# A change to a kernel

A Trainium2 kernel in raw Bass. Each change is traced through the code before it is run; then its result is given, and at the end why.

## The inputs

From the reference program:

~~~python
kernel_name = 'mk_gnn_resnorm_d1_gnn_r8_773865'
_drawn_inputs = setup_inputs
def setup_inputs(seed: int=0):
    np.random.seed(seed)
    _w = jnp.asarray
    def _rec_inputs():
        import jax
        import jax.numpy as jnp
        _gk = jax.random.key(seed)
        x = -0.0003713 + 1 * jax.random.normal(jax.random.fold_in(_gk, 1), (12500, 256), jnp.float32)
        src = jax.random.randint(jax.random.fold_in(_gk, 2), (200000,), 0, 12500, jnp.int32)
        dst = jax.random.randint(jax.random.fold_in(_gk, 3), (200000,), 0, 12500, jnp.int32)
        _o = jnp.argsort(dst, stable=True)
        src = src[_o]
        dst = dst[_o]
        edge_weight = jax.random.uniform(jax.random.fold_in(_gk, 12), (200000,), jnp.float32, 0.0, 0.999998)
        return (x, src, dst, edge_weight)
    x, src, dst, edge_weight = _rec_inputs()
    def _L0_gnn_setup():
        import jax, jax.numpy as jnp
        import numpy as np
        N_NODES = 6250
        N_EDGES = 100000
        IN_DIM, HID_DIM, OUT_DIM, N_HEADS = (256, 256, 64, 4)
        ATT_DIM = OUT_DIM * 2 + 1
        key = jax.random.key(seed)
        ks = jax.random.split(key, 8)
        s = 0.05
        return {'x': jax.random.normal(ks[0], (N_NODES, IN_DIM), dtype=jnp.float32), 'idx': jax.random.randint(ks[1], (2, N_EDGES), 0, N_NODES, dtype=jnp.int32), 'elem': jax.random.uniform(ks[2], (N_EDGES,), dtype=jnp.float32), 'W1': jax.random.normal(ks[3], (N_HEADS, IN_DIM, HID_DIM), dtype=jnp.float32) * s, 'b1': jnp.zeros((N_HEADS, HID_DIM), jnp.float32), 'W2': jax.random.normal(ks[4], (N_HEADS, HID_DIM, OUT_DIM), dtype=jnp.float32) * s, 'b2': jnp.zeros((N_HEADS, OUT_DIM), jnp.float32), 'A1': jax.random.normal(ks[5], (N_HEADS, ATT_DIM, ATT_DIM), dtype=jnp.float32) * s, 'ab1': jnp.zeros((N_HEADS, ATT_DIM), jnp.float32), 'A2': jax.random.normal(ks[6], (N_HEADS, ATT_DIM, 1), dtype=jnp.float32) * s, 'ab2': jnp.zeros((N_HEADS, 1), jnp.float32)}
    _L0_gnn_all = _L0_gnn_setup()
    _L0_gnn_in = {k: v for k, v in _L0_gnn_all.items() if k in ('W1', 'b1', 'W2', 'b2', 'A1', 'ab1', 'A2', 'ab2')}
    del _L0_gnn_all
    return {'x': x, 'src': src, 'dst': dst, 'edge_weight': edge_weight, 'L0_gnn_W1': _L0_gnn_in['W1'], 'L0_gnn_b1': _L0_gnn_in['b1'], 'L0_gnn_W2': _L0_gnn_in['W2'], 'L0_gnn_b2': _L0_gnn_in['b2'], 'L0_gnn_A1': _L0_gnn_in['A1'], 'L0_gnn_ab1': _L0_gnn_in['ab1'], 'L0_gnn_A2': _L0_gnn_in['A2'], 'L0_gnn_ab2': _L0_gnn_in['ab2']}
def setup_inputs(seed=0):
    import zlib
    import numpy as np
    out = dict(_drawn_inputs(seed))
    spreads = {'L0_gnn_b1': (0.0, 0.1),
     'L0_gnn_b2': (0.0, 0.1),
     'L0_gnn_ab1': (0.0, 0.8),
     'L0_gnn_ab2': (0.0, 2.0)}
    factors = {'edge_weight': 8.0, 'L0_gnn_A1': 8.0, 'L0_gnn_A2': 8.0}
    for name, (base, spread) in spreads.items():
        noise = np.random.default_rng([zlib.crc32(name.encode()), seed]).standard_normal(out[name].shape)
        drawn = base * np.exp(spread * noise) if base else spread * noise
        out[name] = jnp.asarray(drawn.astype(out[name].dtype))
    for name, factor in factors.items():
        out[name] = (out[name] * factor).astype(out[name].dtype)
    return out
~~~

## The kernel

This version passes the check below. Parts that the changes do not touch are left out, as marked.

~~~python
from contextlib import ExitStack
import concourse.bass as bass
from concourse import mybir
ALU = mybir.AluOpType
ACT = mybir.ActivationFunctionType
F32 = mybir.dt.float32
I32 = mybir.dt.int32
BF16 = mybir.dt.bfloat16
AX_X = mybir.AxisListType.X
def gnn_layer(nc, x, src, dst, weight, W1, b1, W2, b2, A1, ab1, A2, ab2, out):
    N, D = x.shape
    E = src.shape[0]
    H, _, HID = W1.shape
    DO = W2.shape[2]
    AT = 2 * DO + 1
    P = 128
    WN = 125
    W = N // WN
    GROUPS = W // 4
    EP = 125
    EC = E // EP
    CPI = EC // GROUPS
    SUBS = 4
    LOT = CPI // SUBS
    CH = 4
    CHUNKS = LOT // CH
    assert N == WN * W and E == EP * EC and CPI * GROUPS == EC and CHUNKS * CH * SUBS == CPI
    ZW = H * AT
    HF = DO + 1
    QW = ZW + H * HF
    HALF = 2 * AT
    SB = 4
    RING = 16
    SPB = RING // SB
    NT = (E + W * (P - 1)) // P
    NT = -(-NT // RING) * RING
    NSB = NT // SB
    BODIES = NT // RING
    KC = D // P
    MC = H * HID // P
    NG = 4 * WN
    HI, LO = 16, 8
    HCOL = P // HI
    HB = 32
    assert HI <= W <= HI * LO and EC % (2 * HB) == 0
    EPS = 1e-5
    LOW = -1e30
    qf_table = nc.dram_tensor("qf_table", (N, QW), F32, kind="Internal").ap()
    p_table = nc.dram_tensor("p_table", (N, 3 * ZW), BF16, kind="Internal").ap()
    records = nc.dram_tensor("records", (P * NT, 4), F32, kind="Internal").ap()
    shift_rows = nc.dram_tensor("shift_rows", (NSB, H), F32, kind="Internal").ap()
    ctx = ExitStack()
    with ctx:
        def sb(name, shape, dt=F32):
            return ctx.enter_context(nc.sbuf_tensor(name, shape, dt))
        def sem(name):
            return ctx.enter_context(nc.semaphore(name))
# ... lines 58 to 64 left out
        before = sb("before", [P, P], BF16)
# ... lines 66 to 78 left out
        shift = sb("shift", [P, SPB, H])
# ... lines 80 to 85 left out
        win_pack = sb("win_pack", [1, NSB], I32)
        psum = ctx.enter_context(nc.psum_tensor("psum", [P, 8, 512], F32))
# ... lines 88 to 91 left out
        def carve(n):
            used[0] += n
            return acc[:, used[0] - n:used[0]]
# ... lines 95 to 125 left out
        def carve_z(n):
            used_z[0] += n
            return z[:, used_z[0] - n:used_z[0]]
# ... lines 129 to 151 left out
        z_t = z[:, :].rearrange("p (t n) -> p t n", t=RING)
# ... lines 153 to 171 left out
        s_passed = sem("s_passed")
# ... lines 173 to 200 left out
        s_start = sem("s_start")
        s_win = [sem(f"s_win{n}") for n in range(2)]
        s_win_ready = sem("s_win_ready")
        s_rec = sem("s_rec")
        s_onehot = sem("s_onehot")
        s_oht_mm = sem("s_oht_mm")
        s_oht = sem("s_oht")
        s_z_mm = sem("s_z_mm")
        s_z_ev = sem("s_z_ev")
        s_z_zero = sem("s_z_zero")
        s_gather = [sem(f"s_gather{n}") for n in range(RING)]
        s_dot = sem("s_dot")
        s_e_bias = sem("s_e_bias")
        s_e_leaky = sem("s_e_leaky")
        s_bias_mask = sem("s_bias_mask")
        s_head_max = sem("s_head_max")
        s_drop = sem("s_drop")
        s_decay = sem("s_decay")
        s_decayed = sem("s_decayed")
        s_shift_all = sem("s_shift_all")
        s_tmax = sem("s_tmax")
        s_tmax_t = sem("s_tmax_t")
        s_diag = sem("s_diag")
        s_max_b = sem("s_max_b")
        s_shift = sem("s_shift")
        s_esh = sem("s_esh")
        s_w = sem("s_w")
        s_wf = sem("s_wf")
        s_wf_last = sem("s_wf_last")
        s_agg = sem("s_agg")
        s_acc = sem("s_acc")
        s_c_x = [sem(f"s_c_x{n}") for n in range(2)]
        s_c_shifts = sem("s_c_shifts")
        s_c_const = sem("s_c_const")
        s_c_last = sem("s_c_last")
        s_c_diff = sem("s_c_diff")
        s_c_exp = sem("s_c_exp")
        s_c_onehot = sem("s_c_onehot")
# ... lines 239 to 250 left out
        CG = 5
        CGROUPS = W // CG
        CR = 4
        SC = next(NSB // n for n in range(1, NSB) if NSB % n == 0 and NSB // n <= P)
        KS = NSB // SC
        assert CGROUPS * CG == W and CGROUPS % CR == 0
        used_c = [0, 0]
        def carve_c(n, arena):
            used_c[arena] += n
            return (z, rec_all)[arena][:, used_c[arena] - n:used_c[arena]]
# ... lines 261 to 281 left out
        N_W = 16 * (KC + MC + 2 * H + 5 + 2)
        N_EDGE = 13
        N_PARTS = 7
        N_TAB_STEPS = 15
        N_EMPTY = -(-NT * 4 // (SB * 4 * 16))
        N_TAB = -(-NT // 512)
        def live(i, k, off):
            return not isinstance(i, int) or 0 <= i * SPB + k + off < NSB
        def since(eng, semaphore, count):
            if not (isinstance(count, int) and count <= 0):
                eng.wait_ge(semaphore, count)
        def loop(eng, n, body):
            body(0)
            with eng.Fori(1, n) as g:
                body(g)
        def group_at(g):
            return slice(g, g + 1) if isinstance(g, int) else bass.ds(g, 1)
        def live_c(i, k, off):
            return not isinstance(i, int) or 0 <= i * CR + k + off < CGROUPS
        def finish_pipeline(eng, step):
            for k in range(CR):
                step(0, k)
            with eng.Fori(1, CGROUPS // CR) as i:
                for k in range(CR):
                    step(i, k)
            step(CGROUPS // CR, 0)
            step(CGROUPS // CR, 1)
        def win_at(pack, j):
            return nc.s_assert_within((pack // (1 << 7 * j)) % 128 if j else pack % 128, 0, W - 1,
                                      skip_runtime_bounds_check_because="the table is clipped at W - 1")
        def pipeline(eng, step):
            step(-1, 2)
            step(-1, 3)
            for k in range(SPB):
                step(0, k)
            with eng.Fori(1, BODIES - 1) as i:
                for k in range(SPB):
                    step(i, k)
            for k in range(SPB):
                step(BODIES - 1, k)
            step(BODIES, 0)
            step(BODIES, 1)
        @block.sync
        def _(sp):
            sp.dma_start(src_i[0:EP, :], src.rearrange("(p c) -> p c", p=EP)).then_inc(s_edges, 16)
            sp.dma_start(weight_f[0:EP, :], weight.rearrange("(p c) -> p c", p=EP)).then_inc(s_edges, 16)
            sp.dma_start(dst_i[0:EP, :], dst.rearrange("(p c) -> p c", p=EP)).then_inc(s_edges, 16)
            for k in range(KC):
                sp.dma_start(w1_s[:, k, :, :], W1[:, k * P:(k + 1) * P, :].rearrange("h p n -> p h n")).then_inc(s_weights, 16)
            sp.wait_ge(s_const, 2)
            for m in range(MC):
                h, c = m // (HID // P), m % (HID // P)
                sp.dma_start(w2_s[:, m, (h % 2) * DO:(h % 2 + 1) * DO], W2[h, c * P:(c + 1) * P, :]).then_inc(s_weights, 16)
            for h in range(H):
                for u in range(2):
                    sp.dma_start(ad_s[(h % 2) * DO:(h % 2 + 1) * DO, h // 2, u, (h % 2) * AT:(h % 2 + 1) * AT],
                                 A1[h, u * DO:(u + 1) * DO, :]).then_inc(s_weights, 16)
            sp.dma_start(ab1_b, ab1.rearrange("(a h) n -> a (h n)", a=1).to_broadcast([P, ZW])).then_inc(s_weights, 16)
            sp.dma_start(a2_b[:, :], A2.rearrange("(a h) n b -> a (h n b)", a=1).to_broadcast([P, ZW])).then_inc(s_weights, 16)
            sp.dma_start(ab2_b[:, :], ab2.rearrange("(a h) n -> a (h n)", a=1).to_broadcast([P, H])).then_inc(s_weights, 16)
            sp.dma_start(a_row[0:1, :], A1[:, 2 * DO, :].rearrange("(a h) n -> a h n", a=1)).then_inc(s_weights, 16)
            sp.dma_start(b1_s, b1.rearrange("h (c p) -> p (h c)", p=P), allow_slow_non_contiguous=True).then_inc(s_weights, 16)
            for q in range(2):
# ... lines 345 to 347 left out
            EW = SB * 4 * 16
# ... lines 349 to 355 left out
            def load_x(g):
                since(sp, s_xt_mm, g)
                sp.dma_start(x_rows[0:WN, :, :], x_g[group_at(g), :, :, :].rearrange("a p w n -> (a p) w n")).then_inc(s_x, 16)
            def store(g):
                for w in range(4):
                    sp.wait_ge(s_p_lo, g * 4 + w + 1)
                    sp.dma_start(p_g[group_at(g), w, :, :].rearrange("a p n -> (a p) n"), p_out[0:WN, w % 2, :]).then_inc(s_p_st[w % 2], 16)
                    sp.wait_ge(s_q_ev, g * 4 + w + 1)
                    sp.wait_ge(s_t_ev, g * 4 + w + 1)
                    sp.dma_start(qf_g[group_at(g), w, :, :].rearrange("a p n -> (a p) n"), qf_out[0:WN, w % 2, :]).then_inc(s_qf_st[w % 2], 16)
            def group(g):
                load_x(g + 1)
                store(g)
# ... lines 369 to 375 left out
            for slot in range(2):
                for r in range(3):
                    sp.dma_start(p_win[WN + r:WN + r + 1, slot, :], a_parts[0:1, :]).then_inc(s_a_rows, 16)
            sp.wait_ge(s_a_rows, 16 * 6)
            sp.wait_ge(s_tab_step, N_TAB_STEPS)
# ... lines 381 to 388 left out
            with sp.Fori(0, W // 2) as g:
                for v in range(2):
                    done = sp.value_load(end_prev[0:1, bass.ds(g * 2 + v, 1)], min_val=1, max_val=NT + 1)
                    sp.wait_ge(s_z_mm, done)
                    sp.dma_start(p_win[0:WN, v, :], p_w[bass.ds(g, 1), v, :, :].rearrange("a p n -> (a p) n")).then_inc(s_win[v], 16)
                    sp.wait_ge(s_win[v], g * 16 + 16)
                    sp.sem_inc(s_win_ready, 1)
            x_c = x.rearrange("(g w p) n -> g p w n", w=CG, p=WN)
            sp.wait_ge(s_acc, NT)
            sp.wait_ge(s_shift_all, NSB)
            sp.dma_start(shift_rows.rearrange("(a s) h -> a (s h)", a=1), shift_flat[0:1, :]).then_inc(s_c_shifts, 16)
            sp.wait_ge(s_c_shifts, 16)
            sp.dma_start(c_shift[0:SC, :, :], shift_rows.rearrange("(k s) h -> s k h", s=SC),
                         allow_slow_non_contiguous=True).then_inc(s_c_shifts, 16)
            def load(i, k):
                if live_c(i, k, 0):
                    g = i * CR + k
                    since(sp, s_c_add, g - 1)
                    sp.dma_start(c_x[0:WN, k % 2, :, :], x_c[group_at(g), :, :, :].rearrange("a p w n -> (a p) w n")).then_inc(s_c_x[k % 2], 16)
# ... lines 408 to 411 left out
        def _(pool):
# ... lines 413 to 443 left out
            R = rec_src[0:EP, :].rearrange("p (c n) -> p c n", n=4)
            RB = rec_src[0:EP, :].bitcast(BF16).rearrange("p (c n) -> p c n", n=8)
# ... lines 446 to 461 left out
            def scatter(g):
                for s in range(SUBS):
                    pool.wait_ge(s_at, g * 2 * SUBS + 2 * s + 2)
                    pool.sem_inc(s_passed, 1)
                    for c in range(LOT):
                        pool.indirect_dma_start(
                            out=records, out_offset=bass.IndirectOffsetOnAxis(ap=pos_at[0:EP, s, c:c + 1], axis=0),
                            in_=rec_out[0:EP, s, 4 * c:4 * c + 4], in_offset=None, compute_op=ALU.bypass).then_inc(s_scat[s], 16)
            loop(pool, GROUPS, scatter)
            pool.wait_ge(s_start, 1)
            rec_b = rec[:, :, :].bitcast(BF16)
            def step(i, k):
                def tile(off, j):
                    return i * RING + (k + off) * SB + j
                def take_records():
                    o = (k + 2) % SPB * SB
                    if isinstance(i, int) and (i, k) == (0, 2):
                        pool.wait_ge(s_rec_all, 16)
                    if live(i, k, -2):
                        pool.wait_ge(s_tmax, i * SPB + k - 1)
                    pool.tensor_copy(rec[:, o:o + SB, :], rec_words[:, bass.ds(tile(2, 0), SB), :]).then_inc(s_rec, 1)
                    pool.wait_ge(s_rec, i * SPB + k + 3)
                    pool.tensor_tensor(bias_mask[:, o:o + SB, :], ab2_b[:, :].unsqueeze(1).to_broadcast([P, SB, H]),
                                       rec_b[:, o:o + SB, 5:6].to_broadcast([P, SB, H]), ALU.add).then_inc(s_bias_mask, 1)
                def keep_shift():
                    pool.wait_ge(s_shift, i * SPB + (k - 1))
                    pool.sem_inc(s_passed, 1)
                    pool.tensor_copy(shift_all[:, bass.ds(i * SPB + (k - 2), 1), :].rearrange("p a h -> p (a h)"),
                                     shift[:, (k - 2) % SPB, :]).then_inc(s_shift_all, 1)
                def gather(j):
                    slot = ((k + 1) * SB + j) % RING
                    if j == 0:
                        pool.wait_ge(s_rec, i * SPB + k + 2)
                    if live(i, k, -3):
                        pool.wait_ge(s_agg, tile(-3, j) + 1)
                    pool.sem_inc(s_passed, 1)
                    pool.memset(z_t[:, slot, ZW:QW], 0.0).then_inc(s_z_zero, 1)
                    pool.wait_ge(s_z_zero, tile(1, j) + 1)
                    pool.wait_ge(s_z_ev, tile(1, j) + 1)
                    pool.sem_inc(s_passed, 1)
                    pool.indirect_dma_start(
                        out=z_t[:, slot, :], out_offset=None, in_=qf_table,
                        in_offset=bass.IndirectOffsetOnAxis(ap=rec[:, slot, 3:4].bitcast(I32), axis=0),
                        compute_op=ALU.add).then_inc(s_gather[slot], 16)
                def weight_last():
                    zf = z_t[:, ((k - 1) * SB + SB - 1) % RING, ZW:QW].rearrange("p (h f) -> p h f", f=HF)
                    pool.wait_ge(s_w, i * SPB + k)
                    pool.sem_inc(s_passed, 1)
                    pool.tensor_tensor(zf[:, :, 0:DO], zf[:, :, 0:DO], zf[:, :, DO:HF].to_broadcast([P, H, DO]), ALU.mult)\
                        .then_inc(s_wf_last, 1)
                if live(i, k, 2):
                    take_records()
                if live(i, k, 1):
                    gather(0)
                if live(i, k, -2):
                    keep_shift()
                if live(i, k, 1):
                    gather(1)
                if live(i, k, -1):
                    weight_last()
                if live(i, k, 1):
                    gather(2)
                if live(i, k, 1):
                    gather(3)
            pipeline(pool, step)
            pool.wait_ge(s_acc, NT)
            pool.wait_ge(s_shift_all, NSB)
            pool.memset(c_eps, EPS).then_inc(s_c_const, 1)
            pool.iota(c_id, [[SC, KS]], base=0, channel_multiplier=1, allow_small_or_imprecise_dtypes=True).then_inc(s_c_const, 1)
            def add_x(i, k):
                if live_c(i, k, 0):
                    g = i * CR + k
                    pool.wait_ge(s_c_y, g + 1)
                    pool.wait_ge(s_c_x[k % 2], i * (8 * CR) + (k // 2 + 1) * 16)
                    pool.sem_inc(s_passed, 1)
                    pool.tensor_tensor(c_y[0:WN, k, :, :], c_y[0:WN, k, :, :], c_x[0:WN, k % 2, :, :], ALU.add).then_inc(s_c_add, 1)
            finish_pipeline(pool, add_x)
        @block.tensor
        def _(pe):
# ... lines 541 to 543 left out
            def count_windows(g):
                for b in range(2):
                    pe.wait_ge(s_hist_oh, g * 2 + b + 1)
                    for c in range(0, HB, HCOL):
                        mm = pe.matmul(psum[:, 0, 0:HCOL * LO], hi_oh[0:EP, b, c:c + HCOL, :].rearrange("p c n -> p (c n)"),
                                       lo_oh[0:EP, b, c:c + HCOL, :].rearrange("p c n -> p (c n)"),
                                       start=False, stop=False, skip_group_check=True)
                    mm.then_inc(s_hist, 1)
# ... lines 552 to 557 left out
            def prefix(g, q):
                n = g * (CPI // CH) + q
                pe.wait_ge(s_oh, n + 1)
                since(pe, s_carry, n)
                o = psum[:, q % 2, :]
                for c in range(CH):
                    oh = win_oh[0:EP, q % 2, c, :]
                    pe.matmul(o[:, (c + 1) * W:(CH + 1) * W].rearrange("p (c w) -> p c w", w=W), ones_b[0:EP, :],
                              oh.unsqueeze(1).to_broadcast([EP, CH - c, W]), start=(c == 0), stop=False, skip_group_check=True)
                    mm = pe.matmul(o[:, c * W:(c + 1) * W], before[0:EP, :], oh, start=False, stop=(c == CH - 1),
                                   skip_group_check=True)
                mm.then_inc(s_count, 1)
            def hidden(g, m):
                since(pe, s_h_ev, g * MC + max(m - 1, 0))
                if m == 0:
                    pe.wait_ge(s_xt, g * KC + KC)
                    since(pe, s_q_ev, g * 4)
                h, c = m // (HID // P), m % (HID // P)
                for k in range(KC):
                    mm = pe.matmul(psum[:, 2 + m % 2, 0:NG], w1_s[:, k, h, c * P:(c + 1) * P], x_t[:, k, :],
                                   start=(k == 0), stop=(k == KC - 1))
                mm.then_inc(s_h_mm, 1)
            def feats(g, q):
                if q:
                    pe.wait_ge(s_f_ev, g * 2 + 1)
                for m in range(MC // 2 * q, MC // 2 * (q + 1)):
                    pe.wait_ge(s_h_ev, g * MC + m + 1)
                    mm = pe.matmul(psum[:, 4, 0:NG], w2_s[:, m, :], h_t[:, m, :], start=(m == MC // 2 * q),
                                   stop=(m == MC // 2 * (q + 1) - 1))
                mm.then_inc(s_f_mm, 1)
# ... lines 588 to 633 left out
            pe.sem_inc(s_z_mm, 1)
            def z_parts(t, slot, w):
                pe.wait_ge(s_win_ready, w + 1)
                for half in range(2):
                    for part in range(3):
                        mm = pe.matmul(psum[:, slot % 2 * 2 + half, 0:HALF], onehot_t[:, slot % (RING // 2), :],
                                       p_flat[:, bass.ds((w % 2) * (3 * ZW) + (part * ZW + half * HALF), HALF)],
                                       start=(part == 0), stop=(part == 2))
                mm.then_inc(s_z_mm, 1)
            def step(i, k):
                def tile(off, j):
                    return i * RING + (k + off) * SB + j
                def sum_up(off, j):
                    t, slot = tile(off, j), ((k + off) * SB + j) % RING
                    if j == SB - 1:
                        pe.wait_ge(s_wf_last, i * SPB + (k + off) + 1)
                    else:
                        pe.wait_ge(s_wf, (i * SPB + (k + off)) * (SB - 1) + (j + 1))
                    since(pe, s_acc, t - 1)
                    pe.matmul(psum[:, 4 + slot % 2, 0:H * HF], onehot[:, slot, :], z_t[:, slot, ZW:QW], start=True, stop=True)\
                      .then_inc(s_agg, 1)
                def hidden_src(j):
                    slot = ((k + 1) * SB + j) % RING
                    w = win_at(pack, j)
                    if j == 0:
                        pe.wait_ge(s_oht, i * SPB + k + 2)
                    since(pe, s_z_ev, tile(1, j) - 1)
                    z_parts(tile(1, j), slot, w)
                def turn():
                    pe.wait_ge(s_onehot, i * SPB + k + 3)
                    if live(i, k, 1):
                        pe.wait_ge(s_oht, i * SPB + k + 2)
                    for j in range(SB):
                        mm = pe.transpose(psum[:, 6, j * P:(j + 1) * P], onehot[:, ((k + 2) * SB + j) % RING, :], ident[:, :])
                    mm.then_inc(s_oht_mm, 1)
                def max_t():
                    pe.wait_ge(s_tmax, i * SPB + k)
                    pe.transpose(psum[0:H, 7, 0:P], tile_max[:, (k - 1) % SPB, :], ident[:, :]).then_inc(s_tmax_t, 1)
                def max_to_all():
                    pe.wait_ge(s_diag, i * SPB + k)
                    pe.matmul(psum[:, 7, P:P + H], ones_f[0:H, :], max_diag[:, (k - 1) % SPB, :], start=True, stop=True)\
                      .then_inc(s_max_b, 1)
                if live(i, k, 1):
                    pack = pe.value_load(win_pack[0:1, bass.ds(i * SPB + (k + 1), 1)], min_val=0, max_val=(1 << 28) - 1)
                if live(i, k, -2):
                    sum_up(-2, 1)
                if live(i, k, 1):
                    hidden_src(0)
                if live(i, k, -1):
                    max_t()
                if live(i, k, -2):
                    sum_up(-2, 2)
                if live(i, k, 1):
                    hidden_src(1)
                if live(i, k, -1):
                    max_to_all()
                if live(i, k, -2):
                    sum_up(-2, 3)
                if live(i, k, 1):
                    hidden_src(2)
                if live(i, k, -1):
                    sum_up(-1, 0)
                if live(i, k, 2):
                    turn()
                if live(i, k, 1):
                    hidden_src(3)
            pipeline(pe, step)
            pe.wait_ge(s_c_pick, KS)
            for k in range(KS):
                mm = pe.matmul(psum[:, 0, 0:W * H], ones_f[0:SC, :], c_pick[0:SC, k, :, :].rearrange("p w h -> p (w h)"),
                               start=(k == 0), stop=(k == KS - 1))
            mm.then_inc(s_c_factor, 1)
        @block.scalar
        def _(act):
            act.wait_ge(s_weights, N_W)
            def group(g):
                act.wait_ge(s_xt_mm, g + 1)
                since(act, s_h_mm, g * MC)
                for c in range(KC):
                    act.activation(x_t[:, c, :], psum[:, [7, 4][c], 0:NG], ACT.Copy).then_inc(s_xt, 1)
                since(act, s_f_mm, g * 2)
                for m in range(MC):
# ... lines 716 to 721 left out
                for w in range(4):
                    n = g * 4 + w
                    act.wait_ge(s_p_ev, n + 1)
                    since(act, s_p_st[w % 2], g * 32 + w // 2 * 16)
                    act.activation(p_out[0:WN, w % 2, 0:ZW], p_f[0:WN, :], ACT.Copy).then_inc(s_p_hi, 1)
                    act.wait_ge(s_q_mm, n + 1)
                    since(act, s_qf_st[w % 2], g * 32 + w // 2 * 16)
                    act.activation(qf_out[0:WN, w % 2, 0:ZW].rearrange("p (q n) -> p q n", q=2), psum[0:WN, 2:4, 0:HALF],
                                   ACT.Copy).then_inc(s_q_ev, 1)
                    act.wait_ge(s_p_rest, n + 1)
                    act.activation(p_out[0:WN, w % 2, ZW:2 * ZW], p_f[0:WN, :], ACT.Copy).then_inc(s_p_mid, 1)
            loop(act, GROUPS, group)
            act.wait_ge(s_start, 1)
            def step(i, k):
                def tile(off, j):
                    return i * RING + (k + off) * SB + j
                def weight(off, j):
                    slot = ((k + off) * SB + j) % RING
                    act.wait_ge(s_w, i * SPB + (k + off) + 1)
                    for h in range(H):
                        o = ZW + h * HF
                        op = act.activation(z_t[:, slot, o:o + DO], z_t[:, slot, o:o + DO], ACT.Copy, scale=z_t[:, slot, o + DO:o + HF])
                    op.then_inc(s_wf, 1)
                def take_hidden(j):
                    slot = ((k + 1) * SB + j) % RING
                    act.wait_ge(s_z_mm, tile(1, j) + 2)
                    if live(i, k, -3):
                        act.wait_ge(s_agg, tile(-3, j) + 1)
                    act.activation(z_t[:, slot, 0:ZW].rearrange("p (q n) -> p q n", q=2),
                                   psum[:, slot % 2 * 2:slot % 2 * 2 + 2, 0:HALF], ACT.Copy).then_inc(s_z_ev, 1)
                def exps():
                    o, kk = (k - 1) % SPB * SB, (k - 1) % SPB
                    act.wait_ge(s_esh, i * SPB + k)
                    act.activation(z_t[:, o:o + SB, ZW:QW].rearrange("p t (h f) -> p t h f", f=HF)[:, :, :, DO],
                                   e_sh[:, o:o + SB, :], ACT.Exp).then_inc(s_w, 1)
                    act.wait_ge(s_drop, i * SPB + k)
                    act.activation(decay[:, kk, :], drop[:, kk, :], ACT.Exp).then_inc(s_decay, 1)
                def take_turned():
                    o = k % 2 * SB
                    act.wait_ge(s_oht_mm, i * SPB + k + 3)
                    if live(i, k, 0):
                        act.wait_ge(s_z_mm, tile(0, SB - 1) + 2)
                    act.activation(onehot_t[:, o:o + SB, :].rearrange("p t n -> p (t n)"), psum[:, 6, :], ACT.Copy).then_inc(s_oht, 1)
                if live(i, k, -2):
                    weight(-2, 2)
                if live(i, k, 1):
                    take_hidden(0)
                if live(i, k, 1):
                    take_hidden(1)
                if live(i, k, -1):
                    exps()
                if live(i, k, -1):
                    weight(-1, 0)
                if live(i, k, 1):
                    take_hidden(2)
                if live(i, k, -1):
                    weight(-1, 1)
                if live(i, k, 2):
                    take_turned()
                if live(i, k, 1):
                    take_hidden(3)
            pipeline(act, step)
            act.wait_ge(s_c_diff, 1)
            act.activation(c_exp[0:SC], c_shift[0:SC], ACT.Exp).then_inc(s_c_exp, 1)
            act.wait_ge(s_c_const, 2)
            o_c = out.rearrange("(g w p) n -> g p w n", w=CG, p=WN)
            def scale(i, k):
                g = i * CR + k
                if live_c(i, k, -1):
                    b = (k - 1) % CR
# ... lines 792 to 805 left out
        def _(dve):
            R = rec_src[0:EP, :].rearrange("p (c n) -> p c n", n=4)
# ... lines 808 to 833 left out
            def edge_onehot(g, c, b):
                return dve.tensor_tensor(win_oh[0:EP, b, :, :],
                                         edge_win[0:EP, bass.ds(g * CPI + c, CH)].unsqueeze(2).to_broadcast([EP, CH, W]),
                                         iota_win[0:EP, :, :], ALU.is_equal)
            def count_windows(g):
                for b in range(2):
                    since(dve, s_hist, g * 2 + b)
                    for oh, digit, n in ((hi_oh, edge_hi, HI), (lo_oh, edge_lo, LO)):
                        op = dve.tensor_tensor(oh[0:EP, b, :, :],
                                               digit[0:EP, bass.ds((g * 2 + b) * HB, HB)].unsqueeze(2).to_broadcast([EP, HB, n]),
                                               iota_win[0:EP, 0:1, 0:n].to_broadcast([EP, HB, n]), ALU.is_equal)
                    op.then_inc(s_hist_oh, 1)
            loop(dve, EC // (2 * HB), count_windows)
            dve.wait_ge(s_hist, EC // HB + 1)
            dve.wait_ge(s_masks, 3 + HCOL)
            dve.tensor_tensor(by_col, psum[:, 0, 0:HCOL * LO].rearrange("p (c n) -> p c n", c=HCOL), same_col, ALU.mult).then_inc(s_fold, 1)
            dve.wait_ge(s_fold, 1)
            dve.tensor_reduce(by_lo, by_col.rearrange("p c n -> p n c"), AX_X, ALU.add).then_inc(s_fold, 1)
            dve.wait_ge(s_fold, 2)
            dve.tensor_tensor(by_hi, same_hi, by_lo.unsqueeze(1).to_broadcast([P, HI, LO]), ALU.mult).then_inc(s_fold, 1)
            dve.wait_ge(s_fold_mm, 1)
            dve.tensor_copy(counts[:, :], psum[:, 1, 0:W]).then_inc(s_base, 1)
            dve.wait_ge(s_base, 1)
            dve.tensor_scalar(sizes_i[:, :], counts[:, :], float(P - 1), None, ALU.add).then_inc(s_base, 1)
            dve.wait_ge(s_base, 2)
            dve.tensor_scalar(sizes_i[:, :], sizes_i[:, :], -P, None, ALU.bitwise_and).then_inc(s_base, 1)
            dve.wait_ge(s_base, 3)
            dve.tensor_copy(sizes[:, :], sizes_i[:, :]).then_inc(s_tab_step, 1)
            dve.wait_ge(s_tab_step, 1)
            dve.tensor_tensor_scan(ends[:, :], ones_f[:, 0:W], sizes[:, :], 0.0, ALU.mult, ALU.add).then_inc(s_base, 1)
            dve.wait_ge(s_base, 4)
            dve.tensor_tensor(count_t[:, 1, CH * W:(CH + 1) * W], ends[:, :], sizes[:, :], ALU.subtract).then_inc(s_tab_step, 1)
# ... lines 866 to 868 left out
            def picked(g, s, q):
                n = s * CHUNKS + q
                return g * (SUBS * (CHUNKS + 3)) + (n + 1 + n // CHUNKS * 3)
            def sort_onehot(g, s, q):
                n = g * (CPI // CH) + s * CHUNKS + q
                since(dve, s_count, n)
                since(dve, s_pos, picked(g, s, q - 2))
                edge_onehot(g, s * LOT + q * CH, q % 2).then_inc(s_oh, 1)
            def sort_pick(g, s, q):
# ... lines 878 to 881 left out
                dve.tensor_tensor(count_t[:, q % 2, :].rearrange("p (c w) -> p c w", w=W),
                                  psum[:, q % 2, 0:(CH + 1) * W].rearrange("p (c w) -> p c w", w=W),
                                  count_t[:, (q + 1) % 2, CH * W:].unsqueeze(1).to_broadcast([P, CH + 1, W]), ALU.add).then_inc(s_carry, 1)
                dve.wait_ge(s_carry, n + 2)
                for c in range(CH):
# ... lines 887 to 891 left out
            def sort_places(g, s):
# ... lines 893 to 901 left out
                dve.scalar_tensor_tensor(out=pos_at[0:EP, s, :], in0=pos_p[0:EP, :], scalar=float(NT), in1=pos_t[0:EP, :],
                                         op0=ALU.mult, op1=ALU.add).then_inc(s_at, 1)
                dve.tensor_copy(rec_out[0:EP, s, :].bitcast(I32),
                                rec_src[0:EP, bass.ds((g * CPI + s * LOT) * 4, LOT * 4)].bitcast(I32)).then_inc(s_at, 1)
            pf = p_f[0:WN, :]
            def p_sum(g, w):
                n, b = g * 4 + w, w % 2
                dve.wait_ge(s_p_mm, n + 1)
                since(dve, s_p_lo, n)
                dve.tensor_tensor(pf.rearrange("p (q n) -> p q n", q=2), psum[0:WN, 5:7, 0:HALF],
                                  ab1_b[0:WN, :].rearrange("p (q n) -> p q n", q=2), ALU.add).then_inc(s_p_ev, 1)
                dve.wait_ge(s_t_mm, n + 1)
                since(dve, s_qf_st[b], g * 32 + w // 2 * 16)
                dve.tensor_copy(qf_out[0:WN, b, ZW:QW].rearrange("p (h f) -> p h f", f=HF)[:, :, 0:DO],
                                psum[0:WN, 7, 0:H * DO].rearrange("p (h f) -> p h f", h=H)).then_inc(s_t_ev, 1)
            def p_rest(g, w):
                n, b = g * 4 + w, w % 2
                dve.wait_ge(s_p_hi, n + 1)
                dve.tensor_tensor(pf, pf, p_out[0:WN, b, 0:ZW], ALU.subtract).then_inc(s_p_rest, 1)
            def p_last(g, w):
                n, b = g * 4 + w, w % 2
                dve.wait_ge(s_p_mid, n + 1)
                dve.wait_ge(s_p_rest, n + 1)
                dve.tensor_tensor(p_out[0:WN, b, 2 * ZW:3 * ZW], pf, p_out[0:WN, b, ZW:2 * ZW], ALU.subtract).then_inc(s_p_lo, 1)
            beside = {10: [(p_sum, 0)], 11: [(p_rest, 0)], 12: [(p_last, 0), (p_sum, 1)], 13: [(p_rest, 1)],
                      14: [(p_last, 1), (p_sum, 2)], 15: [(p_rest, 2), (p_last, 2), (p_sum, 3), (p_rest, 3), (p_last, 3)]}
            def group(g):
                for n in range(SUBS * CHUNKS + 1):
                    if n < SUBS * CHUNKS:
                        sort_onehot(g, n // CHUNKS, n % CHUNKS)
                    if n:
                        sort_pick(g, (n - 1) // CHUNKS, (n - 1) % CHUNKS)
                        if n % CHUNKS == 0:
                            sort_places(g, (n - 1) // CHUNKS)
                        for work, w in beside.get(n - 1, []):
                            work(g, w)
# ... lines 938 to 988 left out
            def step(i, k):
                def tile(off, j):
                    return i * RING + (k + off) * SB + j
                def sbn(off):
                    return i * SPB + (k + off)
                if live(i, k, -2):
# ... lines 995 to 997 left out
                def bias():
                    dve.wait_ge(s_dot, tile(-1, SB - 1) + 1)
                    dve.wait_ge(s_bias_mask, sbn(0))
                    dve.tensor_tensor(ev, er, bias_mask[:, o:o + SB, :], ALU.add).then_inc(s_e_bias, 1)
                def leaky():
                    dve.wait_ge(s_e_bias, sbn(0))
                    dve.scalar_tensor_tensor(out=ev, in0=ev, scalar=0.2, in1=ev, op0=ALU.mult, op1=ALU.max).then_inc(s_e_leaky, 1)
                def tiles_max():
                    dve.wait_ge(s_e_leaky, sbn(0))
                    dve.tensor_reduce(tile_max[:, kk, :], ev.rearrange("p t h -> p h t"), AX_X, ALU.max).then_inc(s_tmax, 1)
                def heads_max():
                    dve.wait_ge(s_tmax_t, sbn(0))
                    dve.tensor_reduce(head_max[:, kk:kk + 1], psum[0:H, 7, 0:P], AX_X, ALU.max).then_inc(s_head_max, 1)
                def diagonal():
                    dve.wait_ge(s_head_max, sbn(0))
                    dve.tensor_scalar(max_diag[:, kk, :], ident[0:H, 0:H], head_max[:, kk:kk + 1], None, ALU.mult).then_inc(s_diag, 1)
                def new_shift():
                    dve.wait_ge(s_max_b, sbn(0))
                    since(dve, s_shift, sbn(-1))
                    dve.tensor_tensor(shift[:, kk, :], psum[:, 7, P:P + H], shift[:, kp, :], ALU.max).then_inc(s_shift, 1)
                def shifted():
                    dve.wait_ge(s_shift, sbn(0))
                    dve.tensor_tensor(e_sh[:, o:o + SB, :], ev,
                                      shift[:, kk, :].unsqueeze(1).to_broadcast([P, SB, H]), ALU.subtract).then_inc(s_esh, 1)
                    dve.tensor_tensor(drop[:, kk, :], shift[:, kp, :], shift[:, kk, :], ALU.subtract).then_inc(s_drop, 1)
                def add_sums(j):
                    t = tile(-2, j)
                    a = acc[0:WN, bass.ds(win_at(pack, j) * (H * HF), H * HF)]
                    dve.wait_ge(s_decayed, sbn(-1)) if j == 0 else dve.wait_ge(s_acc, t)
                    dve.wait_ge(s_agg, t + 1)
                    dve.tensor_tensor(a, a, psum[0:WN, 4 + j % 2, 0:H * HF], ALU.add).then_inc(s_acc, 1)
                def decay_sums():
                    a = acc[0:WN, bass.ds(win_at(pack, 0) * (H * HF), H * HF)].rearrange("p (h f) -> p h f", h=H)
                    dve.wait_ge(s_decay, sbn(-1))
                    since(dve, s_acc, tile(-2, 0))
                    dve.tensor_tensor(a, a, decay[0:WN, (k - 2) % SPB, :].unsqueeze(2).to_broadcast([WN, H, HF]), ALU.mult)\
                       .then_inc(s_decayed, 1)
                def onehots():
                    oo = (k + 2) % SPB * SB
                    dve.wait_ge(s_rec, sbn(2) + 1)
                    if live(i, k, -2):
                        dve.wait_ge(s_agg, tile(-2, SB - 1) + 1)
                    dve.tensor_tensor(onehot[:, oo:oo + SB, 0:WN], iota_row[:, :].unsqueeze(1).to_broadcast([P, SB, WN]),
                                      rec[:, oo:oo + SB, 0:1].to_broadcast([P, SB, WN]), ALU.is_equal)
                    dve.tensor_copy(onehot[:, oo:oo + SB, WN:P], rec_b[:, oo:oo + SB, 2:5]).then_inc(s_onehot, 1)
                after = [[[(-1, bias)], [(-1, leaky)], [(-1, tiles_max), (-2, decay_sums)], [(-2, add_sums, 0)]],
                         [[(-1, heads_max)], [(-1, diagonal)], [(-2, add_sums, 1)], [(-1, new_shift)]],
                         [[(-1, shifted)], [(-2, add_sums, 2)], [(2, onehots)], []],
                         [[], [(-2, add_sums, 3)], [], []]]
                for j in range(SB):
                    for h in range(H):
                        if live(i, k, 0):
                            slot = k * SB + j
                            if h == 0:
                                dve.wait_ge(s_gather[slot], i * 16 + 16)
                            own = z_t[:, slot, h * AT:(h + 1) * AT]
                            op = dve.scalar_tensor_tensor(out=own, in0=own, scalar=0.0,
                                                          in1=a2_b[:, h * AT:(h + 1) * AT], op0=ALU.max, op1=ALU.mult,
                                                          accum_out=e_raw[:, slot, h:h + 1])
                            if h == H - 1:
                                op.then_inc(s_dot, 1)
                        for off, work, *args in after[j][h]:
                            if live(i, k, off):
                                work(*args)
            pipeline(dve, step)
            dve.wait_ge(s_acc, NT)
            dve.wait_ge(s_shift_all, NSB)
            dve.tensor_copy(c_last[:, :], last_sb[:, :]).then_inc(s_c_last, 1)
            dve.wait_ge(s_c_shifts, 32)
# ... lines 1067 to 1074 left out
            for k in range(KS):
                dve.tensor_tensor(c_pick[0:SC, k, :, :], c_oh[0:SC, k, :].unsqueeze(2).to_broadcast([SC, W, H]),
                                  c_exp[0:SC, k, :].unsqueeze(1).to_broadcast([SC, W, H]), ALU.mult).then_inc(s_c_pick, 1)
            dve.wait_ge(s_c_factor, 1)
            dve.tensor_copy(c_s[0:WN], psum[0:WN, 0, 0:W * H].rearrange("p (w h) -> p w h", w=W)).then_inc(s_c_coef, 1)
            dve.wait_ge(s_c_coef, 1)
            dve.tensor_tensor(c_d[0:WN], acc_w[0:WN].rearrange("p w (h f) -> p w h f", f=HF)[:, :, :, DO], c_s[0:WN], ALU.mult).then_inc(s_c_coef, 1)
            dve.wait_ge(s_c_coef, 2)
            dve.tensor_scalar(c_d[0:WN], c_d[0:WN], 1e-10, None, ALU.add).then_inc(s_c_coef, 1)
            dve.wait_ge(s_c_coef, 3)
            dve.reciprocal(c_k[0:WN], c_d[0:WN]).then_inc(s_c_coef, 1)
            dve.wait_ge(s_c_coef, 4)
            dve.tensor_tensor(c_k[0:WN], c_k[0:WN], c_s[0:WN], ALU.mult).then_inc(s_c_coef, 1)
            dve.wait_ge(s_c_coef, 5)
            def finish(i, k):
# ... lines 1090 to 1113 left out
                if live_c(i, k, -2):
                    b = (k - 2) % CR
                    dve.wait_ge(s_c_inv, g - 1)
                    dve.scalar_tensor_tensor(out=c_nb[0:WN, b, :], in0=c_mv[0:WN, b, :, 0], scalar=-1.0, in1=c_is[0:WN, b, :],
                                             op0=ALU.mult, op1=ALU.mult).then_inc(s_c_bias, 1)
            finish_pipeline(dve, finish)
_INS = ["x", "src", "dst", "edge_weight", "L0_gnn_W1", "L0_gnn_b1", "L0_gnn_W2", "L0_gnn_b2",
        "L0_gnn_A1", "L0_gnn_ab1", "L0_gnn_A2", "L0_gnn_ab2"]
def kernel(**inputs):
# ... lines 1123 to 1128 left out
    for name in _INS:
        a = _np.ascontiguousarray(inputs[name])
        arrays[f"in_{name}_dram"] = a
        args.append(nc.dram_tensor(f"in_{name}_dram", a.shape, _mybir.dt.from_np(a.dtype), kind="ExternalInput").ap())
    args.append(nc.dram_tensor("out_0_dram", arrays["in_x_dram"].shape, _mybir.dt.float32, kind="ExternalOutput").ap())
# ... lines 1134 to 1137 left out
~~~

## The check

Each version is built for the chip and then run in the instruction-level simulator with its race detector on. The run must end, and the outputs must be finite and agree with the reference within bounds. A version can fail by a data race, a semaphore race, a deadlock, NaN or inf, wrong values, a read of memory that it has not written, or a refusal by the build. The simulator fills memory that was never written with NaN and refuses most reads of bytes that still belong to an earlier tile.

## Change 1, to the kernel above

~~~diff
--- before.py
+++ after.py
@@ -207,7 +207,6 @@
         s_oht = sem("s_oht")
         s_z_mm = sem("s_z_mm")
         s_z_ev = sem("s_z_ev")
-        s_z_zero = sem("s_z_zero")
         s_gather = [sem(f"s_gather{n}") for n in range(RING)]
         s_dot = sem("s_dot")
         s_e_bias = sem("s_e_bias")
@@ -226,7 +225,6 @@
         s_esh = sem("s_esh")
         s_w = sem("s_w")
         s_wf = sem("s_wf")
-        s_wf_last = sem("s_wf_last")
         s_agg = sem("s_agg")
         s_acc = sem("s_acc")
         s_c_x = [sem(f"s_c_x{n}") for n in range(2)]
@@ -495,20 +493,10 @@
                     if live(i, k, -3):
                         pool.wait_ge(s_agg, tile(-3, j) + 1)
                     pool.sem_inc(s_passed, 1)
-                    pool.memset(z_t[:, slot, ZW:QW], 0.0).then_inc(s_z_zero, 1)
-                    pool.wait_ge(s_z_zero, tile(1, j) + 1)
-                    pool.wait_ge(s_z_ev, tile(1, j) + 1)
-                    pool.sem_inc(s_passed, 1)
                     pool.indirect_dma_start(
                         out=z_t[:, slot, :], out_offset=None, in_=qf_table,
                         in_offset=bass.IndirectOffsetOnAxis(ap=rec[:, slot, 3:4].bitcast(I32), axis=0),
-                        compute_op=ALU.add).then_inc(s_gather[slot], 16)
-                def weight_last():
-                    zf = z_t[:, ((k - 1) * SB + SB - 1) % RING, ZW:QW].rearrange("p (h f) -> p h f", f=HF)
-                    pool.wait_ge(s_w, i * SPB + k)
-                    pool.sem_inc(s_passed, 1)
-                    pool.tensor_tensor(zf[:, :, 0:DO], zf[:, :, 0:DO], zf[:, :, DO:HF].to_broadcast([P, H, DO]), ALU.mult)\
-                        .then_inc(s_wf_last, 1)
+                        compute_op=ALU.bypass).then_inc(s_gather[slot], 16)
                 if live(i, k, 2):
                     take_records()
                 if live(i, k, 1):
@@ -517,8 +505,6 @@
                     keep_shift()
                 if live(i, k, 1):
                     gather(1)
-                if live(i, k, -1):
-                    weight_last()
                 if live(i, k, 1):
                     gather(2)
                 if live(i, k, 1):
@@ -645,20 +631,17 @@
                     return i * RING + (k + off) * SB + j
                 def sum_up(off, j):
                     t, slot = tile(off, j), ((k + off) * SB + j) % RING
-                    if j == SB - 1:
-                        pe.wait_ge(s_wf_last, i * SPB + (k + off) + 1)
-                    else:
-                        pe.wait_ge(s_wf, (i * SPB + (k + off)) * (SB - 1) + (j + 1))
+                    pe.wait_ge(s_wf, t + 1)
                     since(pe, s_acc, t - 1)
                     pe.matmul(psum[:, 4 + slot % 2, 0:H * HF], onehot[:, slot, :], z_t[:, slot, ZW:QW], start=True, stop=True)\
                       .then_inc(s_agg, 1)
                 def hidden_src(j):
-                    slot = ((k + 1) * SB + j) % RING
+                    slot = (k * SB + j) % RING
                     w = win_at(pack, j)
                     if j == 0:
-                        pe.wait_ge(s_oht, i * SPB + k + 2)
-                    since(pe, s_z_ev, tile(1, j) - 1)
-                    z_parts(tile(1, j), slot, w)
+                        pe.wait_ge(s_oht, i * SPB + k + 1)
+                    since(pe, s_z_ev, tile(0, j) - 1)
+                    z_parts(tile(0, j), slot, w)
                 def turn():
                     pe.wait_ge(s_onehot, i * SPB + k + 3)
                     if live(i, k, 1):
@@ -673,30 +656,29 @@
                     pe.wait_ge(s_diag, i * SPB + k)
                     pe.matmul(psum[:, 7, P:P + H], ones_f[0:H, :], max_diag[:, (k - 1) % SPB, :], start=True, stop=True)\
                       .then_inc(s_max_b, 1)
-                if live(i, k, 1):
-                    pack = pe.value_load(win_pack[0:1, bass.ds(i * SPB + (k + 1), 1)], min_val=0, max_val=(1 << 28) - 1)
+                if live(i, k, 0):
+                    pack = pe.value_load(win_pack[0:1, bass.ds(i * SPB + k, 1)], min_val=0, max_val=(1 << 28) - 1)
+                    hidden_src(0)
                 if live(i, k, -2):
                     sum_up(-2, 1)
-                if live(i, k, 1):
-                    hidden_src(0)
+                if live(i, k, 0):
+                    hidden_src(1)
+                if live(i, k, -2):
+                    sum_up(-2, 2)
                 if live(i, k, -1):
                     max_t()
+                if live(i, k, 0):
+                    hidden_src(2)
                 if live(i, k, -2):
-                    sum_up(-2, 2)
-                if live(i, k, 1):
-                    hidden_src(1)
+                    sum_up(-2, 3)
                 if live(i, k, -1):
                     max_to_all()
-                if live(i, k, -2):
-                    sum_up(-2, 3)
-                if live(i, k, 1):
-                    hidden_src(2)
+                if live(i, k, 0):
+                    hidden_src(3)
+                if live(i, k, 2):
+                    turn()
                 if live(i, k, -1):
                     sum_up(-1, 0)
-                if live(i, k, 2):
-                    turn()
-                if live(i, k, 1):
-                    hidden_src(3)
             pipeline(pe, step)
             pe.wait_ge(s_c_pick, KS)
             for k in range(KS):
@@ -742,13 +724,6 @@
                         o = ZW + h * HF
                         op = act.activation(z_t[:, slot, o:o + DO], z_t[:, slot, o:o + DO], ACT.Copy, scale=z_t[:, slot, o + DO:o + HF])
                     op.then_inc(s_wf, 1)
-                def take_hidden(j):
-                    slot = ((k + 1) * SB + j) % RING
-                    act.wait_ge(s_z_mm, tile(1, j) + 2)
-                    if live(i, k, -3):
-                        act.wait_ge(s_agg, tile(-3, j) + 1)
-                    act.activation(z_t[:, slot, 0:ZW].rearrange("p (q n) -> p q n", q=2),
-                                   psum[:, slot % 2 * 2:slot % 2 * 2 + 2, 0:HALF], ACT.Copy).then_inc(s_z_ev, 1)
                 def exps():
                     o, kk = (k - 1) % SPB * SB, (k - 1) % SPB
                     act.wait_ge(s_esh, i * SPB + k)
@@ -764,22 +739,13 @@
                     act.activation(onehot_t[:, o:o + SB, :].rearrange("p t n -> p (t n)"), psum[:, 6, :], ACT.Copy).then_inc(s_oht, 1)
                 if live(i, k, -2):
                     weight(-2, 2)
-                if live(i, k, 1):
-                    take_hidden(0)
-                if live(i, k, 1):
-                    take_hidden(1)
+                    weight(-2, 3)
+                if live(i, k, 2):
+                    take_turned()
                 if live(i, k, -1):
                     exps()
-                if live(i, k, -1):
                     weight(-1, 0)
-                if live(i, k, 1):
-                    take_hidden(2)
-                if live(i, k, -1):
                     weight(-1, 1)
-                if live(i, k, 2):
-                    take_turned()
-                if live(i, k, 1):
-                    take_hidden(3)
             pipeline(act, step)
             act.wait_ge(s_c_diff, 1)
             act.activation(c_exp[0:SC], c_shift[0:SC], ACT.Exp).then_inc(s_c_exp, 1)
@@ -1014,6 +980,7 @@
                 def new_shift():
                     dve.wait_ge(s_max_b, sbn(0))
                     since(dve, s_shift, sbn(-1))
+                    since(dve, s_shift_all, i * SPB + k - 3)
                     dve.tensor_tensor(shift[:, kk, :], psum[:, 7, P:P + H], shift[:, kp, :], ALU.max).then_inc(s_shift, 1)
                 def shifted():
                     dve.wait_ge(s_shift, sbn(0))
@@ -1040,16 +1007,26 @@
                     dve.tensor_tensor(onehot[:, oo:oo + SB, 0:WN], iota_row[:, :].unsqueeze(1).to_broadcast([P, SB, WN]),
                                       rec[:, oo:oo + SB, 0:1].to_broadcast([P, SB, WN]), ALU.is_equal)
                     dve.tensor_copy(onehot[:, oo:oo + SB, WN:P], rec_b[:, oo:oo + SB, 2:5]).then_inc(s_onehot, 1)
+                def add_src(off, j):
+                    slot = ((k + off) * SB + j) % RING
+                    dve.wait_ge(s_gather[slot], (i + (k + off) // SPB) * 16 + 16)
+                    dve.wait_ge(s_z_mm, tile(off, j) + 2)
+                    own = z_t[:, slot, 0:ZW].rearrange("p (q n) -> p q n", q=2)
+                    dve.tensor_tensor(own, psum[:, slot % 2 * 2:slot % 2 * 2 + 2, 0:HALF], own, ALU.add).then_inc(s_z_ev, 1)
                 after = [[[(-1, bias)], [(-1, leaky)], [(-1, tiles_max), (-2, decay_sums)], [(-2, add_sums, 0)]],
                          [[(-1, heads_max)], [(-1, diagonal)], [(-2, add_sums, 1)], [(-1, new_shift)]],
                          [[(-1, shifted)], [(-2, add_sums, 2)], [(2, onehots)], []],
                          [[], [(-2, add_sums, 3)], [], []]]
                 for j in range(SB):
+                    if j < SB - 1 and live(i, k, 0):
+                        add_src(0, j + 1)
+                    elif j == SB - 1 and live(i, k, 1):
+                        add_src(1, 0)
                     for h in range(H):
                         if live(i, k, 0):
                             slot = k * SB + j
                             if h == 0:
-                                dve.wait_ge(s_gather[slot], i * 16 + 16)
+                                dve.wait_ge(s_z_ev, tile(0, j) + 1)
                             own = z_t[:, slot, h * AT:(h + 1) * AT]
                             op = dve.scalar_tensor_tensor(out=own, in0=own, scalar=0.0,
                                                           in1=a2_b[:, h * AT:(h + 1) * AT], op0=ALU.max, op1=ALU.mult,
~~~

### Trace

1. The diff in order.
- Names `s_z_zero` and `s_wf_last` are dropped.
- Pool `gather`: the memset of `z_t[:, slot, ZW:QW]` and the waits on `s_z_zero` and `s_z_ev` go; `compute_op` becomes bypass over the whole `z_t` slot.
- Pool `weight_last` goes.
- PE `sum_up` waits `s_wf >= t + 1`; `hidden_src` serves `tile(0, j)` instead of `tile(1, j)`; the PE order changes.
- ACT loses `take_hidden`, gains `weight(-2, 3)`, and runs `take_turned` before `exps`.
- DVE `new_shift` gains a wait on `s_shift_all`.
- DVE gains `add_src`, reading PSUM banks 0-3 and `z_t`, incrementing `s_z_ev`; the dots wait on `s_z_ev`.

2. Does anything still use a removed name? `s_z_zero` occurred only in `gather`, `s_wf_last` only in `weight_last` and `sum_up`. All printed uses are gone.

3. Is the value the same? Before, ACT put the window part in 0:ZW, Pool zeroed ZW:QW, and the DMA added the row. Now the DMA writes the whole row of QW = 516 + 260 = 776 columns, and `dve.tensor_tensor(own, psum[...], own, ALU.add)` adds the 516 PSUM columns as [P, 2, 258]. The sum is the same. Column DO of each head was gathered before too, and `exps` overwrites it before `weight` reads it. The left-out lines choose the padding index; the gather carries no bounds argument that skips a row, so every row is written.

4. Is the new operand legal? One input is PSUM and one is SBUF; the Trainium skill's PSUM page limits a VectorE instruction to one PSUM tensor input, and this has one. Output and SBUF input share one pattern exactly, all fp32. The bypass gather is issued from Pool.

5. Which `s_gather` value does `add_src` wait for? `(i + (k + off) // SPB) * 16 + 16`. At step(-1, 3), `add_src(1, 0)` has slot 16 % 16 = 0 and count (-1+1)*16+16 = 16: the first gather. At (0, 0), j = 0: slot 1, count 16. At (1, 3), `add_src(1, 0)`: slot 0, tile 32, third use, count 48. At (BODIES-1, 3), `live(i, k, 1)` is false. Tile 0 is added in step(-1, 3), and each later tile once, in order. The full 16 per transfer is awaited.

6. Could the gather overwrite a slot in use? Pool at step k fills superblock k+1 over k-3, after `s_agg >= tile(-3, j) + 1`. That matmul waited for `s_wf`, which follows `s_w`, `s_esh`, the dots and `add_src`. So DVE, ACT and PE are all finished with the old contents. The `sem_inc(s_passed, 1)` after the wait stays.

7. Are the `s_wf` counts right? ACT at step k does tiles (-2, 2), (-2, 3), (-1, 0), (-1, 1), which are consecutive. Superblock 0: tiles 0, 1 at step (0, 1), tiles 2, 3 at (0, 2). Hence `t + 1` is exact. At (BODIES, 1), ACT does the last two tiles and PE sums tiles 1, 2, 3 of the last superblock.

8. PSUM banks 0-3: PE writes tile t to banks `slot % 2 * 2` and the next after `s_z_ev >= t - 1`, meaning tile t-2 has been added. DVE reads after `s_z_mm >= t + 2`; one initial increment makes tile 0 complete at 2. Tiles 0 and 1 give counts -1 and 0, so `since` skips them. No bank overlap remains.

9. `onehot_t` has two halves. `take_turned` at step k writes half k % 2 with superblock k+2, over superblock k, which PE now reads during step k. Its wait `s_z_mm >= tile(0, SB - 1) + 2` covers tile 3 of superblock k. PE reads with `s_oht >= i * SPB + k + 1`, produced at step k-2. Bank 6 is protected by `s_oht >= k + 2` before `turn`.

10. Does the new order deadlock? At start DVE in step(-1, 3) issues `onehots` at j = 2, then blocks on tile 0. PE passes `turn` with `s_onehot` 2 and `s_oht` 1, reaches step(0, 0) and multiplies tile 0. ACT and Pool have no need of that DVE step beyond this point.

11. A middle step k, DVE order. `add_src(0, 1)` needs PE `hidden_src(1)`, behind `sum_up(-2, 1)`, whose `s_wf` and `s_acc` come from step k-1. `add_src(0, 2)` needs `sum_up(-2, 2)` and `max_t`; `add_sums(0)` and `tiles_max` were at j = 0, and ACT begins with `weight(-2, 2)`. `new_shift` at j = 1 needs `max_to_all`, behind `sum_up(-2, 3)`; that needs `s_acc` through tile (-2, 1), added at j = 1, h = 2, just earlier. `add_src(0, 3)` needs nothing further than `max_to_all`.

12. `add_src(1, 0)` at j = 3 needs PE step k+1. PE first runs `turn`, which needs `onehots` (j = 2, h = 2), then `sum_up(-1, 0)`. That needs ACT `take_turned`, `exps`, `weight(-1, 0)`; `turn` precedes it on PE, and `shifted` ran at j = 2, h = 0. Its `s_acc` count needs tile (-2, 2), added at j = 2, h = 1. `add_sums(3)`, which runs later, is not required. The cycle is absent.

13. What ordering did `weight_last` carry? It stood on Pool behind `keep_shift`, so its completion led round to DVE. Now the shift slot could be rewritten while Pool reads it. `new_shift` at step k writes superblock k-1 over k-5; `since(dve, s_shift_all, i * SPB + k - 3)` covers copies through k-4. Pool makes that copy at its step k-2, and DVE in step k has already consumed gathers issued at Pool's step k-1, so the wait cannot stall for ever.

14. `rec` and `bias_mask` reuse: `take_records` waits `s_tmax >= k - 1` for superblock k-2. That follows `bias`, the dots, `s_z_ev` and the full `s_gather`, so the DMA has consumed its offsets. The dot's own wait `s_z_ev >= tile(0, j) + 1` gives the same-engine read after write a semaphore, which the Trainium skill's VectorE page names among the cures.

15. PE's `pack` is now loaded under `live(i, k, 0)` for superblock k, and every `hidden_src` uses that guard. The SP window loop waits `s_z_mm` for the earlier window's last tile and is indifferent to the one-step delay. The final phase starts from `s_acc >= NT`, which follows all reads of `z_t`; parts of `finish` and `scale` are left out and unchanged.

16. Forecast: no fault was found in the printed lines. The riskiest new access is `add_src`, reading PSUM and a DMA-written slot in place; `s_gather`, `s_z_mm` and PE's `s_z_ev` wait close it. The shift slot is closed by the added `s_shift_all` wait. The version is expected to pass.

Verdict before the run: it passes the check (chance of passing: 90 in 100).

### Result

The version passed the check. It also gave the right result on a Trainium2 chip.

## Why change 1 passed

A near version failed with a data race:

~~~text
RaceCondition: Single-core race (core 0)
WRITE(shift) without proper synchronization with prior op READ(shift) which is Pool instruction #4538, but this WRITE is only synchronized with Pool instructions through #4536.
Prior Instruction I-1233 :  PL TensorCopy out=[dt.float32@shift_all_set+1644:[[1664, 128], [1, 4]]] in=[dt.float32@shift_set+12:[[16, 128], [1, 4]]]  update:S[s_shift_all]++1
Current Instruction I-7831 : DVE TensorTensor wait:S[s_shift]>=415 out=[dt.float32@shift_set+12:[[16, 128], [1, 4]]] in=[dt.float32@psum_set+3712:[[4096, 128], [1, 4]], dt.float32@shift_set+8:[[16, 128], [1, 4]]] op=AluOpType.max  update:S[s_shift]++1
~~~

From that version to this one:

~~~diff
--- before.py
+++ after.py
@@ -981,4 +981,5 @@
                     dve.wait_ge(s_max_b, sbn(0))
                     since(dve, s_shift, sbn(-1))
+                    since(dve, s_shift_all, i * SPB + k - 3)
                     dve.tensor_tensor(shift[:, kk, :], psum[:, 7, P:P + H], shift[:, kp, :], ALU.max).then_inc(s_shift, 1)
                 def shifted():
~~~

The easiest break was the reuse of `shift`. `new_shift` at step n = `i * SPB + k` writes superblock n-1 over n-5, which `keep_shift` must have copied. `since(dve, s_shift_all, i * SPB + k - 3)` waits for n-3 copies, through n-4, one more than needed.

The near version lacks only that line. In its message, `shift_all_set+1644` is superblock 411 (1644 / 4), `s_shift >= 415` marks superblock 415, and both touch `shift_set+12`. The row of 1664 gives NSB = 416, so this is the last write, at step 416.

Earlier steps were covered: `onehots` of step n-2 waits for `s_rec` from Pool step n-2, after the copy at n-3. `onehots` last runs at step 413. There Pool does `take_records`, the gather of tile 0, then the copy of 411. DVE's `s_bias_mask` wait reaches only `take_records`, likely #4536; the copy is #4538.

The original closed this through `s_wf_last`, and through the `s_z_zero` wait before each gather. Change 1 removes both. Later gather completions did not count: by the message, DVE must be synchronized with Pool through the copy, for example by a wait on its completion or on that of a later Pool compute instruction. The GPSIMD page agrees that an instruction's completion does not hold back the next Pool instruction, so the issue of a later gather proves nothing about the copy.

The trace in hindsight. Step 13 decided it: it found the lost `weight_last` order and the added wait. One phrase in it fails at the tail: "DVE in step k has already consumed gathers issued at Pool's step k-1". At step 416, where the near version raced, Pool step 415 issues no gather, as `live(i, k, 1)` is false. The wait for 413 copies is still met, since copy 412 belongs to Pool step 414 and its own wait needs only `s_shift >= 413`. The step also named only `weight_last`; the removed `s_z_zero` wait was a second route. It did not see that only the last write was exposed. Steps 3 and 15 leaned on left-out lines, and the slot expression `kk` is not printed; the pass settles those for this run, and the PE order of steps 10 to 12.

To carry over. When a change removes Pool work whose semaphores also ordered an earlier Pool read, check each reuse of that read's buffer, especially in the last pipeline steps, where guarded waits such as `onehots` no longer run.
